# A change to a kernel

A Trainium2 kernel in raw Bass. Each change is traced through the code before it is run; then its result is given, and at the end why.

## The inputs

From the reference program:

~~~python
kernel_name = 'mk_macaron_d1_jaxref_r8_d6fcc6'
~~~

The reference program's inputs, by name, type and shape:

~~~text
L0_attn_x: float32 [32, 256, 128]
L0_attn_Wq: float32 [128, 128]
L0_attn_bq: float32 [128]
L0_attn_Wk: float32 [128, 128]
L0_attn_bk: float32 [128]
L0_attn_Wv: float32 [128, 128]
L0_attn_bv: float32 [128]
L0_attn_Wo: float32 [128, 128]
L0_attn_bo: float32 [128]
L0_attn_phase_modulators: float32 [16, 16]
L0_attn_interference_weights: float32 [16]
L0_ffn_cn_w1: float32 [128, 128]
L0_ffn_cn_b1: float32 [128]
L0_ffn_cn_w2: float32 [128, 64]
L0_ffn_cn_b2: float32 [64]
L0_ffn_cn_w3: float32 [64, 32]
L0_ffn_cn_b3: float32 [32]
L0_ffn_cn_w4: float32 [32, 1]
L0_ffn_cn_b4: float32 [1]
L0_ffn_gc_w1: float32 [128, 64]
L0_ffn_gc_b1: float32 [64]
L0_ffn_gc_w2: float32 [64, 32]
L0_ffn_gc_b2: float32 [32]
L0_ffn_gc_w3: float32 [32, 1]
L0_ffn_gc_b3: float32 [1]
L0_ffn_adaptive_range: float32 [1]
~~~

## The kernel

This version passes the check below. Parts that the changes do not touch are left out, as marked.

~~~python
from contextlib import ExitStack
import numpy as np
import concourse.bass as bass
from concourse import mybir
ALU = mybir.AluOpType
ACT = mybir.ActivationFunctionType
AX = mybir.AxisListType
F32 = mybir.dt.float32
I32 = mybir.dt.int32
U32 = mybir.dt.uint32
P = 128
BATCH, SEQ = 32, 256
TOKENS = BATCH * SEQ
TILES = TOKENS // P
HEADS, HD, WL = 16, 8, 16
GROUPS, HPG = 4, 4
STRIP = 32
QUADS, BPQ = BATCH // 4, 4
QTOK = BPQ * SEQ
BANK = 512
# ... lines 21 to 26 left out
_WIDTHS = [
# ... lines 28 to 31 left out
    ("bo", P), ("wo", GROUPS * P),
# ... lines 33 to 40 left out
COL, PARAM_COLS = _columns(_WIDTHS)
# ... lines 42 to 45 left out
def col(params, name, k=0, n=None):
    a, w = COL[name] if name in COL else EARLY[name]
    return params[:, a + k:a + k + (w if n is None else n)]
class Store:
    pass
class Load:
    def __init__(self, nc, ctx, s, x_in, params_in, early_in):
        def sem(name):
            return ctx.enter_context(nc.semaphore(name))
        params_loaded, early_loaded = sem("params_loaded"), sem("early_loaded")
        ones_set, squares_ready, sums_ready = sem("ones_set"), sem("squares_ready"), sem("sums_ready")
        angle_ready, sine_ready, step = sem("angle_ready"), sem("sine_ready"), sem("load_step")
        early = ctx.enter_context(nc.sbuf_tensor("early", [P, EARLY_COLS], F32))
        scratch = ctx.enter_context(nc.sbuf_tensor("guard_scratch", [P, 5 * P], F32))
        angle = ctx.enter_context(nc.sbuf_tensor("guard_angle", [P, 3, HEADS * WL], F32))
        turns = ctx.enter_context(nc.sbuf_tensor("guard_turns", [P, HEADS * WL], I32))
        tops = ctx.enter_context(nc.sbuf_tensor("guard_tops", [P, 4], F32))
        psum = ctx.enter_context(nc.psum_tensor("guard_psum", [P, BANK], F32))
# ... lines 64 to 71 left out
        def vector(dve):
# ... lines 73 to 75 left out
            for k, name in enumerate(("wq", "wk", "bq", "bk")):
# ... lines 77 to 80 left out
            nc.vector.tensor_scalar(angle[:, 0, :], pm, 1.0 / np.pi, 0.5, ALU.mult, ALU.add).then_inc(step, 1)
# ... lines 82 to 87 left out
            nc.vector.scalar_tensor_tensor(out=angle[:, 0, :], in0=angle[:, 1, :], scalar=-hi, in1=pm,
                                           op0=ALU.mult, op1=ALU.add).then_inc(step, 1)
            dve.wait_ge(step, 4)
            nc.vector.scalar_tensor_tensor(out=angle[:, 2, :], in0=angle[:, 1, :], scalar=-(np.pi - hi),
                                           in1=angle[:, 0, :], op0=ALU.mult, op1=ALU.add).then_inc(step, 1)
            dve.wait_ge(step, 5)
            nc.vector.tensor_scalar(angle[:, 0, :], angle[:, 2, :], np.pi / 2, None, ALU.add).then_inc(angle_ready, 1)
# ... lines 95 to 100 left out
            for k in range(2):
                nc.vector.scalar_tensor_tensor(out=scratch[:, (k + 3) * P:(k + 4) * P],
                                               in0=scratch[:, (k + 3) * P:(k + 4) * P], scalar=2.0,
                                               in1=scratch[:, (k + 1) * P:(k + 2) * P],
                                               op0=ALU.mult, op1=ALU.add).then_inc(step, 1)
            dve.wait_ge(step, 9)
            nc.vector.tensor_reduce(tops[:, 0:2], scratch[:, 3 * P:5 * P].rearrange("p (a b) -> p a b", a=2),
                                    AX.X, ALU.max).then_inc(step, 1)
# ... lines 109 to 122 left out
            pe.wait_ge(ones_set, 2)
            pe.wait_ge(squares_ready, 1)
            nc.tensor.matmul(psum[:, 0:2 * P], scratch[:, 0:P], scratch[:, P:3 * P], start=True,
                             stop=True).then_inc(sums_ready, 1)
        def scalar(act):
            act.wait_ge(angle_ready, 1)
            nc.scalar.activation(angle[:, 1, :], angle[:, 0, :], ACT.Sin).then_inc(sine_ready, 1)
            act.wait_ge(sine_ready, 1)
        def vector_late(dve):
            dve.wait_ge(params_loaded, 16)
            ar = col(s.params, "arange")
            nc.vector.tensor_scalar(s.ffn_consts[:, 0:1], ar, 0.3, None, ALU.mult).then_inc(step, 1)
            nc.vector.tensor_scalar(s.ffn_consts[:, 1:2], ar, 0.7, None, ALU.mult).then_inc(step, 1)
            nc.vector.tensor_scalar(s.ffn_consts[:, 2:3], col(s.params, "b4"), 0.5, None, ALU.mult).then_inc(step, 1)
            nc.vector.tensor_scalar(s.ffn_consts[:, 3:4], col(s.params, "gb3"), 0.5, None, ALU.mult).then_inc(step, 1)
            dve.wait_ge(step, 18)
        self.params_loaded = params_loaded
        self.sync, self.vector, self.tensor, self.scalar, self.vector_late = sync, vector, tensor, scalar, vector_late
ST = 16
STEPS = CYCLES * TILES // ST
NORM_GROUPS = TILES // 8
class Norm:
    def __init__(self, nc, ctx, s, tag, psum, bank, keep=None, tiles_of=None):
        def sem(name):
            return ctx.enter_context(nc.semaphore(f"{name}_{tag}"))
        def sb(name, shape):
            return ctx.enter_context(nc.sbuf_tensor(f"{name}_{tag}", shape, F32))
        self.nc, self.s = nc, s
# ... lines 151 to 157 stand in the diff
        self.held = NORM_GROUPS if keep is not None else 2
# ... lines 159 to 164 stand in the diff
        if g:
            dve.wait_ge(self.moments_ready, 8 * g)
        for k in range(8):
            nc.vector.bn_stats(self.stats[:, k, :], self.s.x[:, 8 * g + k, :]).then_inc(self.stats_ready, 1)
        for k in range(8):
            dve.wait_ge(self.stats_ready, 8 * g + k + 1)
            nc.vector.bn_aggr(self.moments[:, 8 * g + k, :], self.stats[:, k, :]).then_inc(self.moments_ready, 1)
    def tiles_for(self, g, engine):
        first = sum(self.tiles[g][:engine])
        return range(first, first + self.tiles[g][engine])
    def root(self, act, g, n=1):
        t = slice(8 * g, 8 * (g + n))
        act.wait_ge(self.moments_ready, 8 * (g + n))
        self.nc.scalar.activation(self.std[:, t], self.moments[:, t, 1], ACT.Sqrt,
                                  bias=self.s.eps[:]).then_inc(self.std_ready, n)
    def scalars(self, dve, g, n=1):
        t = slice(8 * g, 8 * (g + n))
        dve.wait_ge(self.std_ready, g + n)
        self.nc.vector.reciprocal(self.rstd[:, t], self.std[:, t]).then_inc(self.rstd_ready, n)
        dve.wait_ge(self.rstd_ready, g + n)
        self.nc.vector.scalar_tensor_tensor(out=self.shift[:, t], in0=self.moments[:, t, 0], scalar=-1.0,
                                            in1=self.rstd[:, t], op0=ALU.mult, op1=ALU.mult
                                            ).then_inc(self.scalars_ready, n)
        for k in range(g, g + n):
            self.normalise_dve(dve, k)
    def normalise_dve(self, dve, g):
        if self.tiles[g][2]:
            self.await_scalars(dve, g)
            for k in self.tiles_for(g, 2):
                ins = self.nc.vector.tensor_scalar(*self.tile(g, k), ALU.mult, ALU.add)
            ins.then_inc(self.dve_normed, 1)
    def await_scalars(self, eng, g):
        eng.wait_ge(self.scalars_ready, g + 1)
        if g >= self.held:
            eng.wait_ge(self.turned_ready, g - 1)
    def tile(self, g, k):
        t = 8 * g + k
        return (self.normed[:, 8 * (g % self.held) + k, :], self.s.x[:, t, :], self.rstd[:, t:t + 1],
                self.shift[:, t:t + 1])
    def normalise_pool(self, pool, g):
        self.await_scalars(pool, g)
        for k in self.tiles_for(g, 0):
            ins = self.nc.gpsimd.tensor_scalar(*self.tile(g, k), ALU.mult, ALU.add)
        ins.then_inc(self.pool_normed, 1)
    def normalise_act(self, act, g):
        self.await_scalars(act, g)
        for k in self.tiles_for(g, 1):
            dst, rows, rstd, shift = self.tile(g, k)
            ins = self.nc.scalar.activation(dst, rows, ACT.Identity, bias=shift, scale=rstd)
        ins.then_inc(self.act_normed, 1)
    def turn(self, pe, g):
        pe.wait_ge(self.pool_normed, g + 1)
        pe.wait_ge(self.act_normed, g + 1)
        if self.tiles[g][2]:
# ... lines 219 to 229 stand in the diff
        n = 2 * BANK
        if sums is None:
            ins = self.nc.scalar.copy(self.s.ft[:, g * n:(g + 1) * n], self.psum[:, b:b + 2, :].rearrange("p a q -> p (a q)"))
        else:
            for k in range(4):
                q = slice((k % 2) * SEQ, (k % 2 + 1) * SEQ)
                ins = self.nc.scalar.activation(self.s.ft[:, g * n + k * SEQ:g * n + (k + 1) * SEQ],
                                                self.psum[:, b + k // 2, q], ACT.Identity,
                                                accum_out=sums[:, 4 * g + k:4 * g + k + 1])
        ins.then_inc(self.ft_ready, 1)
def norm_phase(nc, s, tag, normed, inputs=None):
    with ExitStack() as ctx:
        psum = ctx.enter_context(nc.psum_tensor(f"ln_psum_{tag}", [P, 4, BANK], F32))
        norm = Norm(nc, ctx, s, tag, psum, 0, normed)
        load = Load(nc, ctx, s, *inputs) if inputs else None
        block = ctx.enter_context(nc.Block())
        def vector(dve):
            for g in range(NORM_GROUPS + 1):
                if g < NORM_GROUPS:
                    if load:
                        dve.wait_ge(s.x_loaded[g * s.x_chunks // NORM_GROUPS], 16)
                    norm.moments_of(dve, g)
                if g:
                    norm.scalars(dve, g - 1)
        def scalar(act):
            for g in range(NORM_GROUPS + 2):
                if g < NORM_GROUPS:
                    norm.root(act, g)
                if 1 <= g <= NORM_GROUPS:
                    norm.normalise_act(act, g - 1)
                if g >= 2:
                    norm.put(act, g - 2, s.row_sums)
            act.wait_ge(norm.ft_ready, NORM_GROUPS)
        def gpsimd(pool):
            for g in range(NORM_GROUPS):
                norm.normalise_pool(pool, g)
        def tensor(pe):
            for g in range(NORM_GROUPS):
                norm.turn(pe, g)
# ... lines 269 to 307 left out
def ffn_phase(nc, s, tag, normed, out):
    with ExitStack() as ctx:
        def sem(name):
            return ctx.enter_context(nc.semaphore(f"{name}_{tag}"))
        def sb(name, shape):
            return ctx.enter_context(nc.sbuf_tensor(f"{name}_{tag}", shape, F32))
        g_mm, g_act, base_ready = sem("g_mm"), sem("g_act"), sem("base_ready")
        l1_ready, h1_ready, l2_ready, h2_ready = sem("l1_ready"), sem("h1_ready"), sem("l2_ready"), sem("h2_ready")
        l3_ready, h3_ready, l4_ready, tanh_ready = sem("l3_ready"), sem("h3_ready"), sem("l4_ready"), sem("tanh_ready")
        coef_ready, prod_ready, rows_ready, rows_kept = (sem("coef_ready"), sem("prod_ready"), sem("rows_ready"),
                                                         sem("rows_kept"))
        turned_ready, ft_ready, half_added, x_ready, stored = (sem("turned_ready"), sem("ft_ready"), sem("half_added"),
                                                               sem("x_ready"), sem("stored"))
        g1, g2, gt, base = (sb("gc_h1", [P, BATCH]), sb("gc_h2", [P, BATCH]), sb("gc_tanh", [P, BATCH]),
                            sb("gc_base", [P, BATCH]))
        h1, h3 = sb("h1", [P, 4, BANK]), sb("h3", [P, BANK])
        h2 = sb("h2", [P, 4, BANK])
# ... lines 325 to 327 left out
        psum = ctx.enter_context(nc.psum_tensor(f"ffn_psum_{tag}", [P, 8, BANK], F32))
        L1, L2, L3, L4, TURN = 0, 2, 4, 5, 6
        norm = Norm(nc, ctx, s, tag + "_next", psum, 2) if out is None else None
        block = ctx.enter_context(nc.Block())
# ... lines 332 to 336 left out
        def chunk_cols(t, c, n=1):
            return bass.ds((t % 4) * (4 * BANK) + c * BANK, n * BANK)
        def iterations(eng, body, context_layer=None):
            for t in range(4):
                body(t, 0, t, False, t % 2)
                if context_layer is not None and t < 3:
# ... lines 343 to 351 left out
        def _(pe):
            def context_layer(k):
                if k:
                    pe.wait_ge(g_act, k)
                w, rows, hidden = (("gw1", P, s.row_sums), ("gw2", 64, g1), ("gw3", STRIP, g2))[k]
                nc.tensor.matmul(psum[0:(64, STRIP, P)[k], TURN + k % 2, 0:BATCH], col(p, w)[0:rows, :],
                                 hidden[0:rows, :], start=True, stop=True).then_inc(g_mm, 1)
            def turn(t, half, odd):
                if half == 0:
                    pe.wait_ge(rows_ready, t - 3)
                if not isinstance(t, int) or t > 4 or half:
                    pe.wait_ge(ft_ready, (t - 4) * 2 + half)
# ... lines 364 to 366 left out
                ins.then_inc(turned_ready, 1)
            def body(t, lo, hi, turns, odd):
# ... lines 369 to 378 left out
                if turns:
                    turn(t, 0, odd)
# ... lines 381 to 388 left out
                if turns:
                    turn(t, 1, odd)
# ... lines 391 to 402 left out
            def layer1(t, half, turns):
                if turns:
                    pe.wait_ge(ft_ready, (t - 4) * 2 + half + 1)
                for c in (2 * half, 2 * half + 1):
                    ins = nc.tensor.matmul(psum[:, L1 + c % 2, :], col(p, "w1"), s.ft[:, chunk_cols(t, c)],
# ... lines 408 to 410 left out
            if norm:
                for g in range(NORM_GROUPS):
                    norm.turn(pe, g)
        @block.scalar
        def _(act):
# ... lines 416 to 423 left out
            def put(t, half):
                act.wait_ge(turned_ready, (t - 4) * 2 + half + 1)
                nc.scalar.copy(s.ft[:, chunk_cols(t, 2 * half, 2)],
                               psum[:, TURN:TURN + 2, :].rearrange("p a q -> p (a q)")).then_inc(ft_ready, 1)
            def body(t, lo, hi, turns, odd):
# ... lines 429 to 435 left out
                if turns:
                    put(t, 0)
# ... lines 438 to 441 left out
                if turns:
                    put(t, 1)
# ... lines 444 to 455 left out
            if norm:
                for g in range(NORM_GROUPS + 2):
                    if g < NORM_GROUPS:
                        norm.root(act, g)
                    if 1 <= g <= NORM_GROUPS:
                        norm.normalise_act(act, g - 1)
                    if g >= 2:
                        norm.put(act, g - 2)
                act.wait_ge(norm.ft_ready, NORM_GROUPS)
        @block.gpsimd
        def _(pool):
# ... lines 467 to 470 left out
            if norm:
                for g in range(NORM_GROUPS):
                    norm.normalise_pool(pool, g)
        @block.vector
        def _(dve):
            dve.wait_ge(g_act, 3)
            nc.vector.tensor_scalar(base[:], gt[:], s.ffn_consts[:, 1:2], 0.1, ALU.mult, ALU.add).then_inc(base_ready, 1)
            dve.wait_ge(base_ready, 1)
            def product(u, first):
# ... lines 480 to 483 left out
                nc.vector.scalar_tensor_tensor(out=coef[:].rearrange("p (b o) -> p b o", o=2),
# ... lines 485 to 487 left out
                                               op0=ALU.mult, op1=ALU.add).then_inc(coef_ready, 1)
# ... lines 489 to 493 left out
            TWIST = ((0, 2, ALU.add), (1, 3, ALU.subtract), (2, 0, ALU.subtract), (3, 1, ALU.add))
            def cycle(u, first):
                product(u, first)
                if not (isinstance(u, int) and u < 2):
                    dve.wait_ge(rows_kept, u - 1)
                    dve.wait_ge(turned_ready, (u - 1) * 2)
# ... lines 500 to 508 left out
            with dve.Fori(STEPS - 8, STEPS - 4) as u:
# ... lines 510 to 512 left out
                nc.vector.scalar_tensor_tensor(out=xs, in0=fresh[:, fresh_tiles(u), :], scalar=0.5, in1=xs,
                                               op0=ALU.mult, op1=ALU.add).then_inc(half_added, 1)
            def last_cycle(u, k):
# ... lines 516 to 519 left out
                for dst, src, op in TWIST:
                    part = xs[:, :, dst * STRIP:(dst + 1) * STRIP]
                    ins = nc.vector.scalar_tensor_tensor(out=part, in0=prod[:, :, src * STRIP:(src + 1) * STRIP],
                                                         scalar=(0.5 if op == ALU.add else -0.5), in1=part,
                                                         op0=ALU.mult, op1=ALU.add)
                ins.then_inc(x_ready, 1)
            for k in range(4):
                last_cycle(STEPS - 4 + k, k)
                if norm:
                    dve.wait_ge(x_ready, k + 1)
                    for g in (2 * k, 2 * k + 1):
                        norm.moments_of(dve, g)
                    if k:
                        for g in (2 * k - 2, 2 * k - 1):
                            norm.scalars(dve, g)
            if norm:
                for g in (NORM_GROUPS - 2, NORM_GROUPS - 1):
                    norm.scalars(dve, g)
        @block.sync
        def _(sp):
            if out is None:
# ... lines 541 to 547 left out
BODIES = QUADS * GROUPS
PAIRS, HPP = 2, 2
# ... lines 550 to 573 left out
def slot_of(turn, phase):
    return (phase * len(TURNS) + turn) % 4
def slots_of(c, phase):
    return [slot_of(n, phase) for n, at in enumerate(TURNS) if at == c]
AT = (("st1", (1, 1, 2, 3)), ("k", (4,)), ("q", (5,)), ("turn", (7,)), ("v", (8,)), ("wo", (9,)),
      ("nat", (10, 11, 12, 12, 16, 17, 20, 20)), ("peak", (22,)), ("st0", (24, 24, 28, 28)))
AT_FIRST = (("natx", (0, 0, 1, 1)), ("peakx", (2, 2)), ("st1", (3, 3, 4, 4)), ("k", (5,)), ("q", (6,)), ("v", (8,))) + AT[6:]
def plan_of(first, last):
    plan = [[] for _ in range(CELLS)]
    for kind, cells in AT_FIRST if first else AT:
        for n, c in enumerate(cells):
# ... lines 585 to 594 left out
            elif kind in ("turn", "wo") and not first:
# ... lines 596 to 611 left out
def attention_phase(nc, s):
    with ExitStack() as ctx:
        def sem(name):
            return ctx.enter_context(nc.semaphore(name))
        def sb(name, shape, dt=F32):
            return ctx.enter_context(nc.sbuf_tensor(name, shape, dt))
        staged, work_ready, work_used = sem("staged"), sem("work_ready"), sem("work_used")
        exp_done, vec_exp_done, cell_done = sem("exp_done"), sem("vec_exp_done"), sem("cell_done")
        pass_done, pv_used, v_ready = sem("pass_done"), sem("pv_used"), sem("v_ready")
        zeros_set, sums_ready, fold_step, folded = sem("zeros_set"), sem("z_ready"), sem("fold_step"), sem("folded")
        wo_staged, part_ready = sem("wo_staged"), sem("part_ready")
        rows = sb("rows", [P, QTOK])
        gp = sb("gp", [P, GCOLS])
        wo_now = sb("wo_now", [STRIP + 1, P])
        km = sb("km", [P, BPQ, SEQ])
        qs = sb("qs", [P, BPQ, SEQ])
        v_next = sb("v_next", [P, BPQ, 2, HPG, STRIP])
        v_now = sb("v_now", [P, BPQ, 2, HPG, STRIP])
        peak = sb("peak", [P, BPQ, 2, P])
        st = s.big[:].rearrange("p (h j b x) f -> p h j b (x f)", h=PAIRS, j=HPP, b=BPQ)
        v_const = sb("v_const", [P, BPQ, 2, PAIRS, STRIP])
        ex = sb("ex", [P, VEC_SLOT + 1, BPQ, 2, SEQ])
        bits = sb("bits", [P, BPQ * BANK], U32)
        frac = sb("frac", [P, BPQ * BANK], U32)
        turned = sb("turned", [P, WL // 2, 8, STRIP])
        sums = sb("sums", [P, WL // 2, 8, HPP])
        gain = sb("gain", [P, WL // 2, 8, HPP])
        part = sb("part", [P, 8, HPP, HD])
        att = sb("att", [P, 8, STRIP])
        att_t = sb("att_t", [STRIP + 1, BPQ, SEQ])
# ... lines 642 to 648 stand in the diff
            for n in range(BODIES):
                body(n, n == 0, n == BODIES - 1, n % GROUPS)
        def taken(eng):
            return eng.If(eng.value_load(s.cos_is_one[0:1, 0:1], min_val=0, max_val=1) == 1)
        def zero(x):
            return isinstance(x, int) and x <= 0
        @block.gpsimd
        def _(pool):
            with taken(pool):
                nc.gpsimd.memset(peak[:], 0.0).then_inc(zeros_set, 1)
                nc.gpsimd.memset(v_next[:], 0.0).then_inc(zeros_set, 1)
                pool.wait_ge(zeros_set, 2)
                nc.gpsimd.memset(att_t[STRIP:STRIP + 1], 1.0 / GROUPS).then_inc(zeros_set, 1)
                pool.wait_ge(zeros_set, 3)
                for j in range(HPG):
                    at = (j % HPP) * V1 + HD
                    nc.gpsimd.memset(v_next[:, :, :, j, at:at + 1], 1.0).then_inc(zeros_set, 1)
                for g in range(NORM_GROUPS):
                    norm.normalise_pool(pool, g)
        @block.sync
        def _(sp):
            with taken(sp):
                def stage(i, used):
                    if used is not None:
                        sp.wait_ge(work_used, used)
                    sp.dma_start(gp[:], s.groups_in[:, bass.ds((i % GROUPS) * GCOLS, GCOLS)]).then_inc(staged, 16)
                    sp.dma_start(rows[:], s.ft[:, bass.ds((i // GROUPS) * QTOK, QTOK)]).then_inc(staged, 16)
                stage(0, None)
                stage(1, PROLOGUE.index(("v", 0)) + 1)
                stage(2, bursts_before(0) + place("v", 0, True, False) + 1)
                with sp.Fori(1, BODIES - 2) as i:
                    stage(i + 2, bursts_before(i) + (place("v", 0, False, False) + 1))
        @block.scalar
        def _(act):
            with taken(act):
                scale = act.alloc_register("channel_scale")
                nc.scalar.activation(table_call[:], s.eps[:], ACT.Exp)
                def body(i, first, last, phase):
                    for turn, c in enumerate(TURNS):
                        pair, within = c // PAIR_CELLS, c % PAIR_CELLS
                        slot = slot_of(turn, phase)
                        k = sorted(slots_of(c, phase)).index(slot)
                        w = 2 * (within // HPP) + k
                        act.reg_load(scale, s.chan_scale[0:1, bass.ds(
                            phase * (HPG * WL) + (pair * HPP + c % HPP) * WL + w, 1)].bitcast(I32))
                        if turn == 0:
                            act.wait_ge(work_used, PROLOGUE.index(("st", (0, BPQ - 1))) + 1 if first else bursts_before(i))
                        elif within == 0 and TURNS[turn - 1] != c:
                            act.wait_ge(work_used, bursts_before(i) + (place("st", (1, BPQ - 1), first, last) + 1))
                        read = TURNS[turn - 4]
                        if turn >= 4:
                            act.wait_ge(cell_done, i * CELLS + (read + 1))
                        elif not first:
                            act.wait_ge(cell_done, (i - 1) * CELLS + (read + 1))
                        nc.scalar.activation(ex[:, slot].rearrange("p b k q -> p (b k q)"),
                                             st[:, pair, c % HPP].rearrange("p b q -> p (b q)"), ACT.Exp,
                                             scale=scale).then_inc(exp_done, 1)
                body_loop(body)
                act.wait_ge(exp_done, BODIES * ACT_BODY)
# ... lines 708 to 718 stand in the diff
            with taken(pe):
                def burst(kind, k, n, slot, i, first, last):
                    if not isinstance(n, int) or n >= 2:
                        pe.wait_ge(work_used, n - 1)
                    n0 = bursts_before(i) if not zero(i + 1) else 0
                    def at(kind, k):
                        return PROLOGUE.index((kind, k)) if zero(i + 1) else place(kind, k, first, last)
                    if kind in ("k", "q"):
                        if kind == "k":
                            pe.wait_ge(staged, (i + 1) * 32 + 32)
                        w = gp[:, GK:GK + P] if kind == "k" else gp[:, GQ:GQ + P]
                        for t in range(2):
                            ins = nc.tensor.matmul(psum[:, slot + t, :], w, rows[:, t * BANK:(t + 1) * BANK],
                                                   start=True, stop=True)
                    elif kind == "v":
                        for t in range(8):
                            ins = nc.tensor.matmul(psum[:, slot, t * STRIP:(t + 1) * STRIP],
                                                   rows[:, t * P:(t + 1) * P], gp[:, GV:GV + STRIP],
                                                   start=(t == 0), stop=(t == 7), skip_group_check=True)
                    elif kind in ("nat", "natx"):
                        h, b = k
                        if k == (0, 0):
                            pe.wait_ge(work_used, n0 + (at("q", 0) + 1))
                        for qc in range(2):
                            for jj in range(HPP):
                                strip = slice((h * HPP + jj) * STRIP, (h * HPP + jj + 1) * STRIP)
                                ins = nc.tensor.matmul(psum[:, slot + jj, qc * SEQ:(qc + 1) * SEQ],
# ... lines 746 to 768 left out
                    elif kind == "turn":
# ... lines 770 to 773 left out
                    elif kind == "wo":
                        pe.wait_ge(work_used, n if last else n0 + (at("turn", 0) + 1))
# ... lines 776 to 781 left out
                def pv(i, c, phase):
# ... lines 783 to 794 left out
                    bank = PV + (c // HPP) % 4
                    for kc in range(2):
                        for b in range(BPQ):
                            ins = nc.tensor.matmul(psum[STRIP * b:STRIP * (b + 1), bank, :],
# ... lines 799 to 801 left out
                    if c in OFFLOADED:
                        power = (bits, frac)[order % 2][:].bitcast(F32).rearrange("p (b k q) -> p b k q", b=BPQ, k=2)
                        for kc in range(2):
                            for b in range(BPQ):
                                ins = nc.tensor.matmul(psum[STRIP * b:STRIP * (b + 1), bank, SEQ:2 * SEQ],
# ... lines 807 to 809 left out
                for n, (kind, k) in enumerate(PROLOGUE):
                    burst(kind, k, n, 2 * (n % 2), -1, False, False)
                def body(i, first, last, phase):
                    n0, u = bursts_before(i), 0
                    for c, bursts in enumerate(plan_of(first, last)):
                        for kind, k in bursts:
                            burst(kind, k, n0 + u, 2 * (u % 2), i, first, last)
# ... lines 817 to 819 left out
                n0 = bursts_before(BODIES - 1) + 6
                pe.wait_ge(pv_used, BODIES * WL)
                norm.turn(pe, 0)
                burst("turn", 0, n0, 0, BODIES, False, True)
                norm.turn(pe, 1)
                burst("wo", 0, n0 + 1, 2, BODIES, False, True)
                for g in range(2, NORM_GROUPS):
                    norm.turn(pe, g)
        @block.vector
        def _(dve):
            with taken(dve):
                def evacuate(kind, k, n, slot, i, first, last):
                    dve.wait_ge(work_ready, n + 1)
                    banks = psum[:, slot:slot + 2, :]
                    n0 = bursts_before(i) if not zero(i + 1) else 0
                    def at(kind, k):
                        return PROLOGUE.index((kind, k)) if zero(i + 1) else place(kind, k, first, last)
                    if kind == "k":
                        dve.wait_ge(staged, (i + 1) * 32 + 32)
                        ins = nc.vector.tensor_scalar(km[:].rearrange("p b q -> p (b q)"),
                                                      banks.rearrange("p a q -> p (a q)"), gp[:, GKA:GKA + 1], None, ALU.add)
                    elif kind == "q":
                        ins = nc.vector.tensor_scalar(qs[:].rearrange("p b q -> p (b q)"),
                                                      banks.rearrange("p a q -> p (a q)"), gp[:, GQB:GQB + 1], None, ALU.add)
                    elif kind == "v":
# ... lines 845 to 847 left out
                        for jj in range(HPP):
                            ins = nc.vector.tensor_tensor(to[:, :, :, jj, jj * V1:jj * V1 + HD], src[:, :, :, jj, :],
                                                          bias[:, :, :, jj, :].to_broadcast([P, 8, PAIRS, HD]), ALU.add)
                    elif kind in ("nat", "natx"):
                        h, b = k
                        to = peak[:, b].rearrange("p c (j s) -> p j c s", s=STRIP)[:, h * HPP:(h + 1) * HPP, :, 0]
                        ins = nc.vector.tensor_reduce(to, banks.rearrange("p j (c q) -> p j c q", c=2), AX.X, ALU.max,
                                                      negate=True)
                    elif kind == "peak":
                        dve.wait_ge(work_used, n0 + (at("q", 0) + 1))
                        strips = slice(0, P // 2 if zero(i + 1) else P)
                        all_q = qs[strips].rearrange("p b q -> p (b q)")
                        ins = nc.vector.tensor_tensor(all_q, all_q, psum[strips, slot:slot + 2, :].rearrange("p a q -> p (a q)"),
                                                      ALU.add)
                    elif kind == "peakx":
                        dve.wait_ge(work_used, PROLOGUE.index(("q", 0)) + 1)
                        some_q = qs[P // 2:P, 2 * k:2 * k + 2].rearrange("p b q -> p (b q)")
                        ins = nc.vector.tensor_tensor(some_q, some_q, psum[P // 2:P, slot, :], ALU.add)
# ... lines 866 to 872 left out
                    elif kind == "turn":
# ... lines 874 to 876 left out
                    elif kind == "wo":
                        cols = s.x[:, bass.ds(((i - 1) // GROUPS) * (2 * BPQ), 2 * BPQ), :].rearrange("p t f -> p (t f)")
                        dve.wait_ge(work_used, n - 2)
                        ins = nc.vector.tensor_tensor(cols, cols, banks.rearrange("p a q -> p (a q)"), ALU.add)
                    ins.then_inc(work_used, 1)
                def exp_pass(name, i, order):
# ... lines 883 to 890 left out
                    if name == "I":
# ... lines 892 to 898 left out
                        nc.vector.tensor_scalar(whole[:], st[:, h, c % HPP].rearrange("p b q -> p (b q)"), factor,
                                                float(EXP_TOP), ALU.mult, ALU.add).then_inc(pass_done, 1)
# ... lines 901 to 906 left out
                    elif name == "Q":
                        dve.wait_ge(pass_done, n + 2)
                        nc.vector.scalar_tensor_tensor(out=e, in0=m, scalar=QM, in1=m, op0=ALU.add,
                                                       op1=ALU.mult).then_inc(pass_done, 1)
                    elif name == "W":
                        dve.wait_ge(pass_done, n + 3)
                        nc.vector.scalar_tensor_tensor(out=m, in0=m, scalar=QW, in1=power, op0=ALU.add,
# ... lines 914 to 917 left out
                    else:
                        dve.wait_ge(pass_done, n + 5)
                        nc.vector.scalar_tensor_tensor(out=e, in0=e, scalar=QQ, in1=m, op0=ALU.add,
# ... lines 921 to 923 left out
                def transpose_out(i, g):
# ... lines 925 to 928 left out
                    nc.vector.transpose(turned[:, 2 * (g % 4):2 * (g % 4) + 2].rearrange("p w c s -> p (w c s)"),
                                        psum[:, PV + g % 4, :]).then_inc(pv_used, 1)
# ... lines 931 to 946 left out
                def tree(i, half):
                    h = i * 4 + half
                    n = i * 16 + half * 4
                    for k, n8 in enumerate((32, 16)):
                        dve.wait_ge(fold_step, n + 2 + k)
                        nc.vector.tensor_tensor(flat[:, 0:n8, 0:HPP * V1 - 1], flat[:, 0:n8, 0:HPP * V1 - 1],
                                                flat[:, n8:2 * n8, 0:HPP * V1 - 1], ALU.add).then_inc(fold_step, 1)
# ... lines 954 to 956 left out
                    if half % 2 == 0:
                        nc.vector.tensor_tensor(to, *pair, ALU.add).then_inc(folded, 1)
                    else:
                        nc.vector.tensor_tensor(part[:], *pair, ALU.add).then_inc(part_ready, 1)
                        dve.wait_ge(part_ready, i * 2 + (half + 1) // 2)
                        dve.wait_ge(folded, h)
                        nc.vector.tensor_tensor(to, to, part[:], ALU.add).then_inc(folded, 1)
                def stage_wo(i):
                    nc.vector.tensor_copy(wo_now[:], p[0:STRIP + 1, bass.ds(COL["wo"][0] + ((i - 1) % GROUPS) * P, P)]
# ... lines 966 to 974 left out
                for n, (kind, k) in enumerate(PROLOGUE):
# ... lines 976 to 979 left out
                    evacuate(kind, k, n, 2 * (n % 2), -1, False, False)
                for h in range(PAIRS):
                    stage_v(h, PROLOGUE.index(("v", 0)) + 1)
                def body(i, first, last, phase):
                    n0, u = bursts_before(i), 0
                    for c, bursts in enumerate(plan_of(first, last)):
                        for kind, k in bursts:
                            if kind == "turn":
                                stage_wo(i)
                            evacuate(kind, k, n0 + u, 2 * (u % 2), i, first, last)
                            u += 1
                        if c == 6 and not first:
                            dve.wait_ge(cell_done, i * CELLS)
                            stage_v(1, bursts_before(i))
                        if c == 31 and not last:
                            dve.wait_ge(cell_done, i * CELLS + PAIR_CELLS)
                            stage_v(0, n0 + (place("v", 0, first, last) + 1))
                        if c == 3 and not first:
                            weight(i - 1, 3)
                        elif c % 8 == 3 and c > 3:
                            weight(i, c // 8 - 1)
                        if c == 4 and not first:
                            tree(i - 1, 3)
                        elif c % 8 == 4 and c > 4:
                            tree(i, c // 8 - 1)
                        if c % 2 == 0 and c >= 4:
                            transpose_out(i, (c - 4) // 2)
                        elif c % 2 == 0 and not first:
                            transpose_out(i - 1, WL - 2 + c // 2)
                        for name, order in PASSES_IN[c]:
                            exp_pass(name, i, order)
                        if last and c in MOMENTS_IN:
                            dve.wait_ge(work_used, n0)
                            norm.moments_of(dve, MOMENTS_IN.index(c))
                body_loop(body)
                transpose_out(BODIES - 1, WL - 2)
                norm.scalars(dve, 0, NORM_GROUPS - 1)
                transpose_out(BODIES - 1, WL - 1)
                weight(BODIES - 1, 3)
# ... lines 1019 to 1029 stand in the diff
            return ctx.enter_context(nc.semaphore(name))
        def sb(name, shape, dt=F32):
            return ctx.enter_context(nc.sbuf_tensor(name, shape, dt))
        g_staged, g_projected, g_operands = sem("g_staged"), sem("g_projected"), sem("g_operands")
        g_scores, g_angles, g_sines = sem("g_scores"), sem("g_angles"), sem("g_sines")
        g_shifted, g_exps, g_mixed = sem("g_shifted"), sem("g_exps"), sem("g_mixed")
        g_turned, g_probs, g_heads_out, g_head_in = sem("g_turned"), sem("g_probs"), sem("g_heads_out"), sem("g_head_in")
        g_att_turned, g_att_in, g_result, g_added = (sem("g_att_turned"), sem("g_att_in"), sem("g_result"),
                                                     sem("g_added"))
        rows, gp = sb("g_rows", [P, SEQ]), sb("g_params", [P, GCOLS])
        all_groups, g_loaded = sb("g_groups", [P, GROUPS * GCOLS]), sem("g_loaded")
        km, qs, v = sb("g_k", [P, SEQ]), sb("g_q", [P, SEQ]), sb("g_v", [P, 2, HD])
        qk = sb("g_qk", [P, 2, SEQ])
        t, angle, whole = sb("g_t", [P, 2, SEQ]), sb("g_angle", [P, 2, SEQ]), sb("g_whole", [P, 2, SEQ])
        turns = sb("g_turns", [P, 2, SEQ], I32)
        sine, x = sb("g_sine", [P, 2, SEQ]), sb("g_x", [P, 2, SEQ])
        e, mix = sb("g_e", [P, 2, SEQ]), sb("g_mix", [P, 2, SEQ])
        negmax, total, gain = sb("g_negmax", [P, 2]), sb("g_total", [P, 2]), sb("g_gain", [P, 2, 2])
        probs = sb("g_probs_t", [P, 2, SEQ])
        att, att_t = sb("g_att", [P, 2, P]), sb("g_att_t", [STRIP, 2, GROUPS, P])
        psum = ctx.enter_context(nc.psum_tensor("g_psum", [P, 8, BANK], F32))
        KQ, V, QK, PT, OUT, AT, RES = 0, 1, 2, 3, 4, 5, 7
        block = ctx.enter_context(nc.Block())
        p = s.params
        def loops(eng, head, channel, head_end, batch_end):
            flag = eng.value_load(s.cos_is_one[0:1, 0:1], min_val=0, max_val=1)
            with eng.If(flag == 0):
                with eng.Fori(0, BATCH) as b:
# ... lines 1058 to 1071 left out
        def _(dve):
            def done():
                nc.vector.drain()
            def head(b, h, n):
                dve.wait_ge(g_loaded, 16)
                nc.vector.tensor_copy(gp[:], all_groups[:, bass.ds((h // HPG) * GCOLS, GCOLS)]).then_inc(g_staged, 1)
                nc.vector.tensor_copy(rows[:], s.ft[:, bass.ds(b * SEQ, SEQ)]).then_inc(g_staged, 1)
# ... lines 1079 to 1081 left out
                nc.vector.tensor_scalar(km[:], psum[:, KQ, 0:SEQ], p[:, bass.ds(j + COL["strip_mask"][0], 1)],
                                        gp[:, bass.ds(j + GKB, 1)], ALU.mult, ALU.add).then_inc(g_operands, 1)
                nc.vector.tensor_scalar(qs[:], psum[:, KQ, SEQ:2 * SEQ], gp[:, GQB:GQB + 1], None,
                                        ALU.add).then_inc(g_operands, 1)
                bias = gp[:, bass.ds(j * HD + GBV, HD)].rearrange("p (o d) -> p o d", o=1).to_broadcast([P, 2, HD])
                src = psum[:, V, 0:2 * STRIP].rearrange("p (k c) -> p k c", k=2)[:, :, bass.ds(j * HD, HD)]
                nc.vector.tensor_tensor(v[:], src, bias, ALU.add).then_inc(g_operands, 1)
# ... lines 1089 to 1092 left out
            def channel(h, w, r):
# ... lines 1094 to 1097 left out
                nc.vector.tensor_scalar(whole[:], angle[:], 0.5 / np.pi, 0.25, ALU.mult, ALU.add)
# ... lines 1099 to 1103 left out
                for part in (6.28125, 2 * np.pi - 6.28125):
                    nc.vector.scalar_tensor_tensor(out=angle[:], in0=whole[:], scalar=-part, in1=angle[:],
                                                   op0=ALU.mult, op1=ALU.add)
                    done()
                nc.vector.tensor_scalar(angle[:], angle[:], np.pi / 2, None, ALU.add)
# ... lines 1109 to 1118 left out
                nc.vector.tensor_reduce(negmax[:], x[:], AX.X, ALU.max, negate=True).then_inc(g_shifted, 1)
# ... lines 1120 to 1124 left out
                for a in range(2):
                    nc.vector.scalar_tensor_tensor(out=mix[:, a, :], in0=e[:, a, :], scalar=gain[:, 1, a:a + 1],
                                                   in1=mix[:, a, :], op0=ALU.mult, op1=ALU.add).then_inc(g_mixed, 1)
# ... lines 1128 to 1134 left out
            def batch_end(b):
# ... lines 1136 to 1140 left out
                nc.vector.tensor_tensor(cols, cols, col(p, "bo").rearrange("p (o f) -> p o f", o=1)
                                        .to_broadcast([P, 2, P]), ALU.add)
                done()
                dve.wait_ge(g_result, b + 1)
                nc.vector.tensor_tensor(cols, cols, psum[:, RES, 0:2 * P].rearrange("p (a f) -> p a f", a=2),
                                        ALU.add).then_inc(g_added, 1)
# ... lines 1147 to 1158 left out
        def _(pe):
# ... lines 1160 to 1187 left out
            def batch_end(b):
# ... lines 1189 to 1195 left out
                for a in range(2):
                    for g in range(GROUPS):
                        ins = nc.tensor.matmul(psum[:, RES, a * P:(a + 1) * P], att_t[:, a, g, :],
                                               col(p, "wo", g * P, P)[0:STRIP, :], start=(a == 0 and g == 0),
# ... lines 1200 to 1203 left out
def build(nc, x_in, params_in, early_in, groups_in, out):
    with ExitStack() as ctx:
        def sb(name, shape, dt=F32):
            return ctx.enter_context(nc.sbuf_tensor(name, shape, dt))
        s = Store()
        s.x_chunks = 8
        s.x_loaded = [ctx.enter_context(nc.semaphore(f"x_loaded_{c}")) for c in range(s.x_chunks)]
# ... lines 1211 to 1213 left out
        s.ft = sb("ft", [P, TOKENS])
        s.big = sb("big", [P, TILES, P])
# ... lines 1216 to 1219 left out
        s.row_sums = sb("row_sums", [P, BATCH])
        s.eps = sb("eps", [P, 1])
        s.cos_is_one = sb("cos_is_one", [1, 1], I32)
        norm_phase(nc, s, "a", s.big, (x_in, params_in, early_in))
        ffn_phase(nc, s, "a", s.big, None)
        attention_phase(nc, s)
        attention_general_phase(nc, s)
        norm_phase(nc, s, "general", s.big)
        ffn_phase(nc, s, "c", s.big, out)
# ... lines 1229 to 1233 left out
def lay_out(d):
    f = np.float32
    par, early = np.zeros((P, PARAM_COLS), f), np.zeros((P, EARLY_COLS), f)
    def put(name, value, rows=P):
        array, a = (par, COL[name][0]) if name in COL else (early, EARLY[name][0])
        array[:rows, a:a + value.shape[-1]] = value
    put("ident", np.eye(P, dtype=f))
# ... lines 1241 to 1243 left out
    put("strip_mask", mask)
    put("w1", d["cn_w1"])
    put("w2", d["cn_w2"])
    put("b1", d["cn_b1"][:, None])
    put("b2", np.concatenate([d["cn_b2"]] * 2)[:, None])
    put("b3", np.concatenate([d["cn_b3"]] * 4)[:, None])
    put("b4", np.broadcast_to(d["cn_b4"], (P, 1)))
# ... lines 1251 to 1254 left out
    put("gw1", d["gc_w1"])
    put("gw2", d["gc_w2"], 64)
    put("gw3", np.broadcast_to(d["gc_w3"], (STRIP, P)), STRIP)
    put("gb1", d["gc_b1"][:, None], 64)
    put("gb2", d["gc_b2"][:, None], STRIP)
    put("gb3", np.broadcast_to(d["gc_b3"], (P, 1)))
    put("arange", np.broadcast_to(d["adaptive_range"], (P, 1)))
    put("wq", d["Wq"])
    put("wk", d["Wk"])
    put("bq", np.broadcast_to(d["bq"], (P, P)))
    put("bk", np.broadcast_to(d["bk"], (P, P)))
    put("bo", np.broadcast_to(d["bo"], (P, P)))
    put("iw", np.broadcast_to(d["interference_weights"], (P, WL)))
    put("pm", np.broadcast_to(d["phase_modulators"].T.reshape(-1), (P, HEADS * WL)))
    put("wo", d["Wo"].reshape(GROUPS, STRIP, P).transpose(1, 0, 2).reshape(STRIP, GROUPS * P), STRIP)
    par[STRIP, COL["wo"][0]:COL["wo"][0] + GROUPS * P] = np.tile(d["bo"], GROUPS)
# ... lines 1271 to 1299 left out
~~~

## The check

Each version is built for the chip and then run in the instruction-level simulator with its race detector on. The run must end, and the outputs must be finite and agree with the reference within bounds. A version can fail by a data race, a semaphore race, a deadlock, NaN or inf, wrong values, a read of memory that it has not written, or a refusal by the build. The simulator fills memory that was never written with NaN and refuses most reads of bytes that still belong to an earlier tile. The race detector takes semaphore waits and drains, with what follows from them, as order. Queue order serves between TensorE's matmuls and transposes, except in the row-tile case below; on another engine it does not order a compute instruction's write after an earlier compute instruction's read, whatever the distance. It also counts as data races, when nothing orders them, two engines on one PSUM bank and 32-partition quadrant, reads included; two matmuls from different row tiles of one tiling mode into one bank and quadrant; and two Pool instructions in which different Q7 cores both read or both write the same 16 partitions, the cores being counted from each operand's start partition. A wait on an engine's compute instruction covers its earlier compute instructions. Most reads of SBUF or PSUM bytes last written under another tensor's name are refused, padding included.

## Change 1, to the kernel above

~~~diff
--- before.py
+++ after.py
@@ -151,7 +151,7 @@
         self.stats_ready, self.moments_ready, self.std_ready = sem("stats_ready"), sem("moments_ready"), sem("std_ready")
         self.rstd_ready, self.scalars_ready = sem("rstd_ready"), sem("scalars_ready")
         self.pool_normed, self.act_normed, self.dve_normed = sem("pool_normed"), sem("act_normed"), sem("dve_normed")
-        self.turned_ready, self.ft_ready = sem("ln_turned_ready"), sem("ln_ft_ready")
+        self.turned_ready, self.ft_ready, self.summed = sem("ln_turned_ready"), sem("ln_ft_ready"), sem("ln_summed")
         self.stats, self.moments = sb("ln_stats", [P, 8, 6]), sb("ln_moments", [P, TILES, 2])
         self.std, self.rstd = sb("ln_std", [P, TILES]), sb("ln_rstd", [P, TILES])
         self.shift = sb("ln_shift", [P, TILES])
@@ -159,6 +159,7 @@
         self.normed = keep if keep is not None else sb("ln_normed", [P, 16, P])
         tiles = (5, 2, 1) if keep is not None else (5, 3, 0)
         self.tiles = [tiles] * NORM_GROUPS if tiles_of is None else tiles_of
+        self.sums_by_dve = tiles_of is not None
         self.psum, self.bank = psum, bank
     def moments_of(self, dve, g):
         nc = self.nc
@@ -219,11 +220,19 @@
             pe.wait_ge(self.dve_normed, sum(1 for n in self.tiles[:g + 1] if n[2]))
         if g >= 2:
             pe.wait_ge(self.ft_ready, g - 1)
+            if self.sums_by_dve:
+                pe.wait_ge(self.summed, g - 1)
         for k in range(8):
             b = self.bank + 2 * (g % 2) + k // 4
             ins = self.nc.tensor.transpose(self.psum[:, b, (k % 4) * P:(k % 4 + 1) * P],
                                            self.normed[:, 8 * (g % self.held) + k, :], col(self.s.params, "ident"))
         ins.then_inc(self.turned_ready, 1)
+    def row_sums(self, dve, g):
+        dve.wait_ge(self.turned_ready, g + 1)
+        b = self.bank + 2 * (g % 2)
+        self.nc.vector.tensor_reduce(self.s.row_sums[:, 4 * g:4 * g + 4],
+                                     self.psum[:, b:b + 2, :].rearrange("p a (k q) -> p (a k) q", k=2), AX.X, ALU.add
+                                     ).then_inc(self.summed, 1)
     def put(self, act, g, sums=None):
         act.wait_ge(self.turned_ready, g + 1)
         b = self.bank + 2 * (g % 2)
@@ -642,7 +651,7 @@
         table_call = sb("table_call", [P, 1])
         psum = ctx.enter_context(nc.psum_tensor("att_psum", [P, 8, BANK], F32))
         PV = 4
-        norm = Norm(nc, ctx, s, "c", psum, PV, s.big, [(6, 2, 0)] * (NORM_GROUPS - 1) + [(3, 2, 3)])
+        norm = Norm(nc, ctx, s, "c", psum, PV, s.big, [(5, 3, 0)] * (NORM_GROUPS - 1) + [(3, 2, 3)])
         block = ctx.enter_context(nc.Block())
         p = s.params
         def body_loop(body):
@@ -708,11 +717,11 @@
                 norm.root(act, 0, NORM_GROUPS - 1)
                 norm.normalise_act(act, 0)
                 for g in range(1, NORM_GROUPS + 1):
-                    if g == NORM_GROUPS - 1:
-                        norm.root(act, g)
+                    if g == NORM_GROUPS - 2:
+                        norm.root(act, NORM_GROUPS - 1)
                     if g < NORM_GROUPS:
                         norm.normalise_act(act, g)
-                    norm.put(act, g - 1, s.row_sums)
+                    norm.put(act, g - 1)
                 act.wait_ge(norm.ft_ready, NORM_GROUPS)
         @block.tensor
         def _(pe):
@@ -1019,11 +1028,18 @@
                 tree(BODIES - 1, 3)
                 stage_wo(BODIES)
                 n0 = bursts_before(BODIES - 1) + 6
-                for u, kind in enumerate(("turn", "wo")):
-                    evacuate(kind, 0, n0 + u, 2 * (u % 2), BODIES, False, True)
+                evacuate("turn", 0, n0, 0, BODIES, False, True)
+                norm.row_sums(dve, 0)
+                evacuate("wo", 0, n0 + 1, 2, BODIES, False, True)
+                norm.row_sums(dve, 1)
                 dve.wait_ge(work_used, n0 + 2)
                 norm.moments_of(dve, NORM_GROUPS - 1)
+                for g in range(2, NORM_GROUPS - 3):
+                    norm.row_sums(dve, g)
                 norm.scalars(dve, NORM_GROUPS - 1)
+                for g in range(NORM_GROUPS - 3, NORM_GROUPS):
+                    norm.row_sums(dve, g)
+                dve.wait_ge(norm.summed, NORM_GROUPS)
 def attention_general_phase(nc, s):
     with ExitStack() as ctx:
         def sem(name):
~~~

### Trace

1. The hunks, in order.
 - `Norm.__init__`: one more semaphore, `ln_summed_{tag}`, for every `Norm`.
 - `self.sums_by_dve = tiles_of is not None`: a flag.
 - `turn`: an extra PE wait on `summed` for g >= 2. New method `row_sums`: a VectorE `tensor_reduce` from PSUM banks b and b+1 into `s.row_sums`.
 - Attention `norm`: tiles (6,2,0) become (5,3,0) for groups 0..6; group 7 stays (3,2,3).
 - Attention ScalarE tail: `root` for group 7 moves one trip earlier; `put` loses its `sums` argument, so it is a plain copy.
 - Attention VectorE tail: the `turn`/`wo` evacuations are unrolled, `row_sums` calls go between and after them, and a final wait on `summed` is added.

2. Semaphore name and flag. TILES = 8192/128 = 64, so NORM_GROUPS = 8. The printed tags are "a", "a_next", "c" and "general", so `ln_summed_c` is distinct. Of the printed constructors only the attention one passes `tiles_of`; the others keep `sums_by_dve` False and never wait on `summed`. No stray wait arises there.

3. Tile split. 5+3+0 = 8 and 3+2+3 = 8. `tiles_for(g, 0)` is 0..4 and `tiles_for(g, 1)` is 5..7, so every tile is written once. `dve_normed` is awaited only where `n[2]` is nonzero: group 7, count 1, and `normalise_dve` gives one increment there. `held` is 8 because `keep` is `s.big`, so `if g >= self.held` never fires. Closed.

4. Operands of `row_sums`. The input `self.psum[:, b:b + 2, :]` is [P,2,512]; `"p a (k q) -> p (a k) q"` with k=2 gives [P,4,256]. The steps merge, because a has step 512 and k has step 256. The output is `row_sums[:, 4*g:4*g+4]`, 4 columns in SBUF. VectorE may read PSUM and takes a single PSUM tensor here. Column 4g + 2a + k matches the old `4 * g + k` with bank `b + k // 2` and half `k % 2`. The values agree with the removed ScalarE accumulation. For g=7 the columns are 28..31, within BATCH = 32.

5. Does the removal of `sums` leave `s.row_sums` unwritten? Groups 0 and 1 are called explicitly, `range(2, 5)` gives 2, 3, 4 and `range(5, 8)` gives 5, 6, 7. All 32 columns are written, and `dve.wait_ge(norm.summed, NORM_GROUPS)` waits for 8 increments, the number issued.

6. Can the tails deadlock?
 - VectorE runs `scalars(dve, 0, 7)` early, then stops at `row_sums(0)`, which needs `turned_ready` >= 1. PE gives it in `norm.turn(pe, 0)`, ahead of `burst("turn", ...)`, after Pool and ScalarE normalise group 0.
 - The "turn" burst follows and VectorE evacuates it only after `row_sums` order permits: the evacuation is listed before `row_sums(0)`, and PE issues turn(0), then the burst. No circle.
 - PE then runs `turn(1)` with no `summed` wait (g < 2) and the "wo" burst, which waits on `work_used` n, already met by the "turn" evacuation.
 - PE `turn(2)` needs `ft_ready` >= 1 and `summed` >= 1; `put(0)` and `row_sums(0)` both come before it.
 - VectorE runs `moments_of(7)`, reaching `moments_ready` 64, then `row_sums` 2, 3, 4. `turn(4)` needs `summed` >= 3 and `ft_ready` >= 3.
 - ScalarE at g=6 calls `root(act, 7)`, having issued `put(0)`..`put(4)`. `put(4)` needs `turned_ready` >= 5, and `turn(4)` needs nothing of group 7's `root` or `scalars`. `root` then finds `moments_ready` at 64.
 - VectorE `scalars(7)` waits `std_ready` >= 8 = 7 + 1. It then normalises three tiles and sums groups 5, 6, 7.
 No cycle appears.

7. Are PE writes ordered against the new reads? `turn(g)` uses banks 4 + 2*(g%2) and the next one; g=0 gives 4 and 5, g=1 gives 6 and 7, g=2 gives 4 and 5 again. `turn(2)` waits `summed` >= 1, so `row_sums(0)` has finished, and `ft_ready` >= 1, so `put(0)` has. Middle trip `turn(5)`: `summed` >= 4 and `ft_ready` >= 4 cover group 3, the previous user of 6 and 7. PE against either reader is closed. The evacuation bursts use slots 0 and 2, banks 0..3, apart from these.

8. Are the two readers ordered against each other? For one g, ScalarE does `act.wait_ge(self.turned_ready, g + 1)` and then `nc.scalar.copy(... self.psum[:, b:b + 2, :] ...)`. VectorE does `dve.wait_ge(self.turned_ready, g + 1)` and then reduces `self.psum[:, b:b + 2, :]`. Both read the same two banks on all 128 partitions, so all four quadrants, and both are released by the same PE increment. The check counts two engines on one bank and quadrant, reads included. The Trainium skill (PSUM page) states that ScalarE-read with VectorE-read on one bank and quadrant raises `PSUM_COLLISION`, with colliding readers mostly getting wrong data.

9. Does some indirect chain separate them? Tested per group.
 - Group 0, `put(0)` before `row_sums(0)`: `put(0)` signals `ft_ready`, whose awaiter in this tail is PE `turn(2)` and later. `row_sums(0)` waits only on `turned_ready` >= 1 and, before that, the "turn" evacuation's `work_ready`, which PE gives before `turn(2)`. No path from `put(0)`.
 - Group 0, the other way: `row_sums(0)` signals `summed`, awaited by PE `turn(2)` and by VectorE's last line. `put(0)` follows `normalise_act(1)`, which waits on `scalars_ready` >= 2, already set by `scalars(dve, 0, 7)`. The later `evacuate("wo")` increments `work_used`, which ScalarE does not await here. No path.
 - Group 3: `put(3)` waits for `turned_ready` >= 4; `turn(3)` waits `summed` >= 2, so it follows `row_sums(1)`, not `row_sums(3)`. `row_sums(3)` waits for `turned_ready` >= 4 only. No path.
 - Group 5: VectorE has waited on `std_ready` 8, whose `root` follows `put(0)`..`put(4)` on ScalarE, so those are covered, but `put(5)` comes after that `root`. ScalarE's `root(7)` waits on `moments_ready` 64, covering `row_sums` 0 and 1 only. Unordered.
 - Group 7: `put(7)` and `row_sums(7)` both wait `turned_ready` >= 8 and nothing else. Unordered.
 Every group has the pair open.

10. Did the old version have this pair? Its sums came from `accum_out` in the same ScalarE instruction that evacuated, so these banks had one reader per group. The new second reader has a guard towards PE only.

11. Remaining places. `row_sums` columns written by VectorE are disjoint per group, and the tail's ScalarE no longer writes them. Group 7's `root` one trip earlier reads moments after `moments_ready` 64. Both close.

12. Weighing. Build legality, shapes, values and progress hold on the printed lines. The fault met first is the unordered ScalarE copy and VectorE reduce on PSUM banks 4 and 5 for group 0, recurring for every group. No wait or drain stands between them, so the detector should report a PSUM bank conflict. The one uncertainty is whether the guarded branch runs on these inputs; the tail belongs to `taken`, the branch for `cos_is_one`. The forecast is a data race.

Verdict before the run: it fails with a data race (chance of passing: 4 in 100).

### Result

The version failed with a data race.

~~~text
PsumBankConflict: PSUM bank conflict (core 0): DVE READ(att_psum) and the earlier Activation READ(att_psum) both use PSUM bank 4, partitions 0-31, and nothing orders them: the earlier instruction is Activation instruction #2073 and engine DVE is only synchronized with Activation instructions through #2069.
Prior Instruction I-7913 : ACT TensorCopy wait:S[ln_turned_ready_c]>=1 out=[dt.float32@ft_set:[[8192, 128], [1, 1024]]] in=[dt.float32@att_psum_set+2048:[[4096, 128], [1, 1024]]]  update:S[ln_ft_ready_c]++1
Current Instruction I-30665 : DVE TensorReduce wait:S[ln_turned_ready_c]>=1 out=[dt.float32@row_sums_set:[[32, 128], [1, 4]]] in=[dt.float32@att_psum_set+2048:[[4096, 128], [256, 4], [1, 256]]] op=AluOpType.add axis=AxisListType.X  update:S[ln_summed_c]++1
~~~

## Trying a fix

Steps 8 and 9 found this. The message's Activation instruction #2073, a TensorCopy, is `put(0)`; the DVE TensorReduce is `row_sums(0)`; both wait on `ln_turned_ready_c` >= 1 for bank 4. A repair that keeps both reads of these banks must order them: copy first, inside `row_sums`, covers every group.

~~~diff
--- before.py
+++ after.py
@@ -229,5 +229,5 @@
         ins.then_inc(self.turned_ready, 1)
     def row_sums(self, dve, g):
-        dve.wait_ge(self.turned_ready, g + 1)
+        dve.wait_ge(self.ft_ready, g + 1)
         b = self.bank + 2 * (g % 2)
         self.nc.vector.tensor_reduce(self.s.row_sums[:, 4 * g:4 * g + 4],
~~~

`ft_ready` >= g + 1 puts each reduce after the copy of its banks, and through it after the transposes; `summed` still holds `turn(g + 2)` back. The new risk is a deadlock: `put(0)` to `put(4)` precede `root` of group 7, `moments_of` of group 7 needs only `put(0)` and `put(1)`, and sums 5 to 7 follow `scalars`. No cycle appears. A hidden fault on a left-out line remains possible, but a pass is likely. Chance of passing: 91 in 100.

The patched version passed the check.

The run confirms that the conflict is gone and that no deadlock or second fault followed; the patched version was not run on a chip. The patch cures the fault: either reader could go first, and one order between them was needed. It gives up the overlap of the copy and the reduction on one pair of banks, which was the fault, and keeps the sums on VectorE. No other printed place needs mending.

## Why change 1 failed

The deciding rule, two engines on one bank and quadrant with reads included, stands in the check; the Trainium skill's PSUM page agrees. The new `summed` wait in `turn` orders only PE's later overwrite. The original kernel summed with `accum_out` in the ScalarE activations that evacuated the banks, so no second engine read them. A chip would be harmed whenever the reads overlap (not run).

The trace in hindsight. Step 8 decided it, naming the two reads and their common release; step 9 showed that no indirect chain orders them. The message confirms group 0, bank 4; the open pairs of the other groups were not reported one by one.

Step 3 gives the tiles 0..4 and 5..7 for every g, but they hold for groups 0 to 6 only; with (3, 2, 3) group 7 gives Pool 0..2, ScalarE 3..4 and VectorE 5..7. Its conclusion that every tile is written once stands.

Step 6 is false in "then stops at `row_sums(0)`": `evacuate("turn", 0, n0, 0, BODIES, False, True)` comes first on VectorE, as the same step's next bullet says. That bullet's "only after `row_sums` order permits" is false too: no `row_sums` call precedes that evacuation on VectorE. The step's conclusion of no cycle survives, and the patched version, with its later start of each sum, ended as well.

Step 9 leaves out one awaiter of `ft_ready`, ScalarE's own closing `act.wait_ge(norm.ft_ready, NORM_GROUPS)`; it orders nothing on VectorE, so the step's finding stands.

Step 10 is loose in "the same ScalarE instruction that evacuated": `for k in range(4)` issued four activations per group, each evacuating and summing its own quarter. Its point about one reading engine holds.

Step 12's doubt whether the `taken` branch runs is settled: both reported instructions lie in it. The trace named no second fault.

To carry over. When a reduction is moved to a second engine that reads the PSUM banks another engine evacuates, check that the two readers are ordered against each other, directly or through a chain of waits, wherever they share a bank and 32-partition quadrant, because ordering each against the PE writer is not enough. Starting the reduction behind the evacuation's semaphore closes the pair.
